# A change to a kernel

A Trainium2 kernel in raw Bass. Each change is traced through the code before it is run; then its result is given, and at the end why.

## The inputs

From the reference program:

~~~python
kernel_name = 'mk_decoder_preln_d2_seqx_r8_96b17c'
~~~

The reference program's inputs, by name, type and shape:

~~~text
x: float32 [4, 512, 128]
ctx_1024: float32 [4, 32, 128]
mask_1xSxS2_ff0: float32 [1, 512, 32]
mask_BxS2_bf0: bool [4, 32]
L0_attn_W_in: float32 [128, 4096]
L0_attn_b_in: float32 [4096]
L0_attn_W_out: float32 [1024, 128]
L0_attn_b_out: float32 [128]
L0_xattn_kernel_q: float32 [1, 1, 128, 128]
L0_xattn_kernel_k: float32 [1, 1, 128, 128]
L0_xattn_kernel_v: float32 [1, 1, 128, 128]
L0_xattn_bias_q: float32 [128]
L0_xattn_bias_k: float32 [128]
L0_xattn_bias_v: float32 [128]
L0_ffn_q_w: float32 [128, 128]
L0_ffn_q_b: float32 [128]
L0_ffn_k_w: float32 [128, 64]
L0_ffn_k_b: float32 [64]
L0_ffn_v_w: float32 [128, 64]
L0_ffn_v_b: float32 [64]
L0_ffn_o_w: float32 [128, 128]
L0_ffn_o_b: float32 [128]
L0_ffn_router_w: float32 [128, 8]
L0_ffn_router_b: float32 [8]
L0_ffn_w1: float32 [8, 128, 256]
L0_ffn_b1: float32 [8, 256]
L0_ffn_w2: float32 [8, 256, 128]
L0_ffn_b2: float32 [8, 128]
L1_attn_wq: float32 [128, 1024]
L1_attn_wk: float32 [128, 1024]
L1_attn_wv: float32 [128, 1024]
L1_attn_wo: float32 [1024, 128]
L1_attn_q_norm_w: float32 [1024]
L1_attn_k_norm_w: float32 [1024]
L1_xattn_Wq: float32 [128, 128]
L1_xattn_bq: float32 [128]
L1_xattn_Wkv: float32 [128, 256]
L1_xattn_bkv: float32 [256]
L1_xattn_Wout: float32 [128, 128]
L1_xattn_bout: float32 [128]
L1_ffn_w_gate: float32 [352, 128]
L1_ffn_w_up: float32 [352, 128]
L1_ffn_w_down: float32 [128, 352]
~~~

## The kernel

This version passes the check below. Parts that the changes do not touch are left out, as marked.

~~~python
from contextlib import ExitStack
import numpy as np
import concourse.bass as bass
from concourse import mybir
P = 128
B = 4
S = 512
QT = S // P
CK = 32
BANK = 512
BANKS = 8
H0, E0 = 16, 64
PAIRS = H0 // 2
UNITS = B * PAIRS
EPS0 = 1e-4
HC, KPH, HDC = 16, 4, 8
GROUPS = HC // 4
WINS = B * GROUPS
CSTEPS = 8 * WINS
CLAG = 11
PT_SLOTS = 12
NE, FE = 8, 256
HD1 = 8
WINDOW = 16
NEG = -1e9
TILES1 = [(0, 128, 0, 0), (128, 112, 112, 1), (240, 112, 224, 1), (352, 112, 336, 1), (464, 48, 384, 2)]
HX, DX = 16, 8
FI = 352
FCH = [(0, 128), (128, 128), (256, 96)]
BLK = 16
ALU = mybir.AluOpType
ACT = mybir.ActivationFunctionType
AX = mybir.AxisListType
F32 = mybir.dt.float32
BF16 = mybir.dt.bfloat16
U32 = mybir.dt.uint32
U8 = mybir.dt.uint8
def constant_columns():
    cols = {}
    part = np.arange(P)
    cols["ident"] = np.eye(P)
    half = part // E0
    cols["pairsum"] = (half[:, None] == half[None, :]).astype(np.float32)
    cols["ones"] = np.ones((P, P))
    row, head = part % 32, part // 32
    term = row // KPH
    q_part = np.array([0, 0, 1, 0, 2, 1, 0, 0])[term]
    k_part = np.array([0, 1, 0, 2, 0, 1, 0, 0])[term]
    for name, which in (("q", q_part), ("k", k_part)):
        cols[f"{name}_drops_high"] = (which >= 1).astype(np.float32)[:, None]
        cols[f"{name}_drops_mid"] = (which == 2).astype(np.float32)[:, None]
    piece = part % 32
    cols["piece_drops_high"] = (piece >= 1).astype(np.float32)[:, None]
    cols["piece_drops_mid"] = (piece == 2).astype(np.float32)[:, None]
    cols["is_piece"] = (piece < 3).astype(np.float32)[:, None]
# ... lines 56 to 66 stand in the diff
    slopes = (2.0 ** (-8.0 / HD1)) ** np.arange(HD1)
    out = np.zeros((3, P, HD1, P), np.float32)
    for kind, off in enumerate((0, 16, 80)):
        rel = np.arange(P)[None, :] - off - np.arange(P)[:, None]
        for h in range(HD1):
            out[kind, :, h, :] = np.where((rel > 0) | (rel < -WINDOW), NEG, slopes[h] * rel)
    return out.transpose(1, 0, 2, 3).reshape(P, -1)
def constant_places():
    at, places = 0, {}
    for name, a in constant_columns().items():
        places[name] = (at, a.shape[1])
        at += a.shape[1]
    return places, at
NORMS = [(0, b) for b in range(B)] + [(1, 0), (1, 1), (2, 0), (1, 2), (2, 1), (2, 2), (1, 3), (2, 3)]
NORMS += [(k, b) for k in (3, 4, 5) for b in range(B)]
STREAM = [(0, 0), (0, 1), (1, 0), (0, 2), (1, 1), (1, 2), (0, 3), (1, 3)]
STREAM += [(k, b) for k in (2, 3, 4) for b in range(B)]
def norm_no(k, b):
    return NORMS.index((k, b)) + 1
def stream_no(k, b):
    return STREAM.index((k, b)) + 1
def after_batch(u, units_after):
    b, p = divmod(u - units_after - 1, PAIRS)
    return b - 1 if p == 0 and 1 <= b < B else None
EARLY = UNITS - 2
def first_norm(u, units_after):
    b = u - units_after + 1
    return b if 1 <= b < B else None
TAIL = {"scores2": 1, "values0": 2, "gated30": 5,  "sums31": 6, "logits2": 12, "gated31": 13, "out2": 14, "add2": 15,
        "pieces": 15, "rstd22": 16, "add3": 16, "rstd13": 18, "normal22": 18, "turn22": 19, "normal13": 20, "turn13": 21,
        "queries3": 24, "scores3": 27, "logits3": 30, "out3": 33, "add33": 34, "rstd23": 35, "normal23": 37, "turn23": 38}
FOLD = {"turn": 36, "router": 40}
BIAS_WINDOWS = range(4, 8)
UP_WINDOWS = range(8, 12)
def out_key(v):
    return ("out0b", B - 1) if v >= EARLY else ("out0", v // PAIRS)
def closes(v):
    return v % PAIRS == PAIRS - 1 or v == EARLY - 1
def open_pieces(v):
    return sum(not closes(i) for i in range(v + 1))
def ln_job(k, b, pool):
    return [(("ln", k, b), 1, [("xt_ready", norm_no(k, b))], pool)]
def cross_queries_job(b, pool):
    return [(("xq", b), 1, [("xq_sb", b + 1)], pool)]
def cross_scores_job(b, pool):
    return [(("xs", b), 1, [("xs_relu", b + 1)], pool)]
def cross_out_job(b, pool):
    return [(("xo", b), 1, [("x_new", stream_no(1, b))], pool)]
def weighted_values_job(u, pool):
    return [(("PV", u), 1, [("h_done", u + 1)], pool)]
def row_sums_job(u, pool):
    return [(("RS", u), 1, [("rs_log", u + 1)], pool)]
def ahead(u):
    return [v for v in ((1, 2) if u == 0 else (u + 2,)) if v < UNITS]
def psum_jobs():
    jobs = []
    jobs += ln_job(0, 0, "A")
    jobs += [(("tb", 0), 1, [("bias_cols", 1)], "A")]
    def project_pair(u):
        return [(("K", u), 1, [("k_sb", u + 1), ("ksq", u + 1)], "A"), (("Q", u), 1, [("mq_scaled", u + 1), ("qsq", u + 1)], "A")]
    def project_values_and_gates(u):
        return [(("V", u), 1, [("v_sb", u + 1)], "A"), (("G", u), 1, [("g_sb", u + 1)], "A")]
    def query_norms(u):
        return [(("q2", u), 1, [("q2_sb", u + 1)], "A")]
    def key_norms(u):
        return [(("k2", u), 1, [("k2_sb", u + 1)], "A")]
    def scores(u, half):
# ... lines 134 to 320 left out
def stage_e_jobs():
# ... lines 322 to 324 left out
    def scores(n, pool):
        return [(("eS", n), 1, [("e_biased", n + 1)], pool)]
# ... lines 327 to 380 left out
    at = {name: 0 for name in POOLS}
# ... lines 382 to 395 left out
def decoder_kernel(nc, a, out):
    places, n_consts = constant_places()
    placed = place_jobs(psum_jobs())
    with ExitStack() as ctx:
# ... lines 400 to 402 left out
        def sem(name):
            if name not in sems:
                sems[name] = ctx.enter_context(nc.semaphore(name))
            return sems[name]
        PS = ctx.enter_context(nc.psum_tensor("PS", [P, BANKS, BANK], F32))
# ... lines 408 to 415 left out
        def const(name):
            at, n = places[name]
            return C[:, at:at + n]
        ident = const("ident")
# ... lines 420 to 442 left out
        WQ = sb("WQ", [P, 2, H0, E0])
        WKVG = sb("WKVG", [P, 3, H0, E0])
# ... lines 445 to 459 left out
        W2 = sb("W2", [P, NE, 2, P])
# ... lines 461 to 464 left out
        def carve(at, shape, dt=F32):
            n = int(np.prod(shape))
# ... lines 467 to 475 left out
        D, at = carve(0, [2, QT, 2, S])
        MQ, at = carve(at, [2, S])
        SK, at = carve(at, [2, S])
        KSQ, at = carve(at, [S])
        VA, at = carve(at, [3, QT, P])
        GA, at = carve(at, [3, S])
        QX, at = carve(at, [S])
        RR, at = carve(at, [S])
        GR, at = carve(at, [S])
        K2, at = carve(at, [2, QT, 2])
        WPAIR, at = carve(at, [2, S])
        WSUM, at = carve(at, [2, 2, S])
        HT, at = carve(at, [3, S])
        MT, at = carve(at, [S])
        xqT, at = carve(at, [S])
        xkT, at = carve(at, [P])
        xv, at = carve(at, [P])
        xtmp, at = carve(at, [P])
        LT, at = carve(at, [S])
        WX, at = carve(at, [2, GROUPS, P])
        V32, at = carve(at, [2, S])
        HI, at = carve(at, [2, S], BF16)
        R1, at = carve(at, [2, S])
        MSK = R1[:, 0].rearrange("p (t d) -> p t d", t=QT)
        MID, at = carve(at, [2, S], BF16)
        STK, at = carve(at, [4, 2, S], BF16)
        NMX, at = carve(at, [2, QT, 4])
        RMX, at = carve(at, [QT, 4])
        TMX, at = carve(at, [2, QT, P], BF16)
        RCP, at = carve(at, [QT, 4])
        VC0, at = carve(at, [QT, HC, 32])
        PT = [carve(k, [2, S])[0] for k in (0, 1024, 2048, 3072, 8192, 9216, 4096, 5120, 6144, 7168, 10240, 11264)]
        assert len(PT) == PT_SLOTS
        STKQ, at = carve(30900, [2, S], BF16)
# ... lines 510 to 513 left out
        AOS, at = carve(12288, [2, S])
        at += S
        AOTOK, at = carve(at, [2, QT, HC * KPH])
        VC1, at = carve(15392, [QT, HC, 32])
# ... lines 518 to 522 left out
        W1F, at = carve(18560, [NE, P])
        OWT, at = carve(at, [64])
        RWF, at = carve(at, [NE])
        RBF, at = carve(at, [NE])
        BN1, at = carve(at, [2 * NE])
        OBB, at = carve(at, [P])
        LOGITS, at = carve(at, [B * QT, NE])
        assert at <= 19984
        at = 0
        ROUTER = {}
        for name in ("shifted", "exp", "is_top", "first", "without_first", "second", "chosen", "weights",
                     "probs", "ranked", "combine"):
            ROUTER[name], at = carve(at, [B * QT, NE])
        TOKEN = {}
        for name in ("max", "sum", "sum_inv", "top", "rank", "weight_sum", "weight_sum_eps", "weight_inv"):
            TOKEN[name], at = carve(at, [B * QT])
        WQT, at = carve(at, [3, 3 * P])
        W_SCRATCH = []
        for shape in ([4, 32], [FI], [FI], [FI]):
            t, at = carve(at, shape)
            W_SCRATCH.append(t)
        WT = []
        for _ in range(2):
            t, at = carve(at, [8, P])
            WT.append(t)
        CT, at = carve(at, [B, S])
        assert at <= 8192
        ACC, at = carve(8192, [2, S])
        TMP, at = carve(at, [2, S])
        H1, at = carve(at, [2, 2, S])
        assert at <= 12288
        flat_q = WQ[:].rearrange("p a h e -> p (a h e)")
        flat_kvg = WKVG[:].rearrange("p k h e -> p (k h e)")
        R1Q = flat_q[:, 1024:1536]
        HIQ = flat_q[:, 1536:1792].bitcast(BF16)
        MIDQ = flat_q[:, 1792:2048].bitcast(BF16)
        WQK1 = [flat_q[:, 0:1024], flat_q[:, 1024:2048]]
        WV1 = flat_kvg[:, 0:1024]
        WO1 = flat_kvg[:, 1024:2048].rearrange("p (h d) -> p h d", h=HD1)
        MQK1 = flat_q[:, 0:1024]
        NVO1 = flat_kvg[:, 0:1024]
        WVT, _ = carve(20480, [8, P])
        WTS, _ = carve(21504, [8, P])
        W8, _ = carve(22528, [8])
        GM = flat_kvg[:, 2048:2304].rearrange("p (m d) -> p m d", m=2)
        WGU = flat_kvg[:, 2304:2304 + 2 * FI].rearrange("p (i n) -> p i n", i=2)
        WD = Wout[:, 0:3, :]
        QT1, at = carve(0, [HD1, S])
        OT1, at = carve(at, [S])
        KTOK, _ = carve(at, [2, 3, P])
        at += 4 * HD1 * P
        ZT, _ = carve(20480, [2, HD1, S])
        SM, at = carve(at, [3, HD1, P])
        PT1, at = carve(at, [2, HD1, P])
        XQK, at = carve(at, [2, 2, S])
        YM, at = carve(at, [2, QT, P])
        NM1, at = carve(at, [3, HD1])
        SUM1, at = carve(at, [3, HD1])
        RC1, at = carve(at, [3, HD1])
        SS = sb("SS", [P, B, 2, QT])
        RL = sb("RL", [P, B, 2, QT])
        RMS = sb("RMS", [P, B, 2, QT])
        BM, at = carve(at, [3, HD1, P])
        ZY = BV[:].rearrange("p h e -> p (h e)").rearrange("p (m t d) -> p m t d", m=2, t=QT)
        flat_w1 = W1[:].rearrange("p e f -> p (e f)")
        EW = {}
        at = 0
        for name, n in (("q", P), ("k", P), ("v", P), ("out", P), ("bias_v", P), ("bias_out", P)):
            EW[name] = flat_w1[:, at:at + n]
            at += n
        MK8 = sb("MK8", [P, B * CK], U8)
        MB = BXV[:].rearrange("p (b c) -> p b c", b=B)
# ... lines 595 to 603 stand in the diff
        QTX, at = carve(28672, [B, S])
        NME, at = carve(at, [2, HX])
        SUE, at = carve(at, [3, HX])
        RCE, at = carve(at, [3, HX])
        assert at <= 30848
        X_SCRATCH = [[], []]
        at = 8704
        for shape in ([4, 2 * FI // BLK], [2 * FI], [2 * FI], [2 * FI]):
            t, at = carve(at, shape)
            X_SCRATCH[0].append(t)
        assert at <= 13824
        X_SCRATCH[1].append(carve(17000, [4, 2 * FI // BLK])[0])
        for k in (13824, 17352, 18760):
            X_SCRATCH[1].append(carve(k, [2 * FI])[0])
        YQ, at = carve(20480, [2, QT, P])
        XQT, at = carve(at, [B, S])
        SG, at = carve(at, [2, 2, FI])
        HF, at = carve(at, [2, FI])
        HQ, at = carve(at, [2, 2, FI])
        HQT, at = carve(at, [2, 2, 3 * P])
        assert at <= 28672
        for name in ("d_weights_in", "bias_in", "e_weights_in", "gram_turned", "gram", "zy", "ss", "r_log",
                     "r_rms", "ym", "xqk", "d_q", "d_k", "d_biased", "d_keys", "d_z_low", "d_z_high", "d_max", "d_exp", "d_norm", "d_pt",
                     "d_ot", "folded_weights", "folded_values", "folded_scores", "e_k", "e_v4", "e_vx", "e_kx", "e_ctx4", "e_q", "e_biased", "e_shift", "e_max",
                     "f_rounded", "f_added", "e_exp", "e_rc", "e_p", "e_pt", "e_o", "xb4", "mask_bias",
                     "f_weights_in", "f_wq", "f_w", "f_yq", "f_x", "f_silu", "f_h", "f_hq", "f_ht", "x_final"):
            sem(name)
        for name in ("expand_rows_in", "expand_cols", "expanded", "c_init", "c_v", "c_v32", "c_high",
                     "c_rest", "c_mid", "c_stack", "c_max", "c_tmx", "c_qm", "c_exp",
                     "c_aos", "c_ao", "c_aot", "fold_turned", "fold_router", "folded_up", "fold_bias", "fold_ones", "r_logits", "r_shift", "r_exp", "r_comb", "r_ct",
                     "h1_ready", "acc_set", "weighed", "summed", "cw_in", "row_set", "xy", "x_part", "out_piece"):
            sem(name)
        for b in range(B):
            sem(f"x_in{b}")
        for name in ("bv_in", "cols_in", "win_first_in", "out_done", "consts_in", "win_in", "rows_in",
                     "bcast_in", "xw_in", "identb_ready", "pieces_set", "bias_cols", "ln_stats", "ln_log", "ln_rstd", "ln_y",
                     "xt_ready", "dve_chain", "mq_scaled", "mq_squared", "k_sb", "ksq", "v_sb", "g_sb",
                     "qsq", "q2_sb", "q_high", "q_rest", "q_mid", "q_stack", "k2_sb", "guarded", "rooted", "logged", "w_ready", "w_paired", "w_summed", "rs_log",
                     "rs_inv", "gr", "h_done", "x_biased", "x_new", "mask_sb", "xk_sb", "xv_sum", "xv_sb",
                     "xq_sb", "xs_relu", "logits"):
            sem(name)
        block = ctx.enter_context(nc.Block())
        def early(i, steps_after):
            b, e = divmod(i - steps_after, NE)
            return b - 1 if e == 0 and 1 <= b < B else None
        def turn_biases(pe, begin, done):
            pe.wait_ge(sem("expand_rows_in"), 16 * 48)
            o = begin(("tb", 2))
            for i in range(2 * GROUPS):
                mm = pe.transpose(o[:, i:i + 1], QKROW[:, i, :], ident[0:1, 0:1])
            done(mm, ("tb", 2))
        def project_values(pe, begin, done, b):
            pe.wait_ge(sem("cw_in"), 160)
            pe.wait_ge(sem("xt_ready"), norm_no(2, b))
            o = begin(("cV", b))
            for kt in range(QT):
                mm = pe.matmul(o[:, kt * 64:kt * 64 + 64], XT[:, b, kt * P:(kt + 1) * P], VW[:],
                               start=True, stop=True)
            done(mm, ("cV", b))
        def prepare_heads(pe, begin, done, w):
            b, g = divmod(w, GROUPS)
            pe.wait_ge(sem("expanded"), 2)
            pe.wait_ge(sem("xt_ready"), norm_no(2, b))
            o = begin(("cQK", w))
            for side in range(2):
                mm = pe.matmul(o[:, side, :], WX[:, side, g, :], XT[:, b], start=True, stop=True)
            done(mm, ("cQK", w))
        def tensor_c(pe, begin, done, ln_turn, tail):
# ... lines 672 to 675 left out
            def maxima(n, j):
# ... lines 677 to 680 left out
                r = slice(32 * (2 * pair + j), 32 * (2 * pair + j) + 32)
                done(pe.matmul(begin(("cS", n, j)), STK[r, w % 4, 0, t * P:(t + 1) * P], STK[r, w % 4, 1, :],
                               start=True, stop=True), ("cS", n, j))
            def fold_biases(o, part):
                c = NCOL["L0_ffn_o_b"]
                for i in range(4):
                    e, half = divmod(4 * part + i, 2)
                    pe.matmul(o[:, i:i + 1], W1[:, e, half * P:(half + 1) * P], BN[:, c:c + 1], start=True, stop=True)
            def fold_up(o, part):
                for i in range(2):
                    e = 2 * part + i
# ... lines 692 to 705 left out
            def shifted(n):
# ... lines 707 to 711 left out
                for j in range(2):
                    r = slice(32 * (2 * pair + j), 32 * (2 * pair + j) + 32)
# ... lines 714 to 813 left out
            def up(i):
                b, e = divmod(i, NE)
                for c in range(2):
                    r = slice(64 * c, 64 * c + 64)
# ... lines 818 to 821 left out
            for i in range(B * NE):
# ... lines 823 to 841 left out
                for t in range(QT):
                    for c in range(2):
                        mm = pe.matmul(o[:, t * P:(t + 1) * P], H1[:, i % 2, c, t * P:(t + 1) * P], W2[:, e, c, :],
# ... lines 845 to 934 left out
        def expand_weights(dve, link):
# ... lines 936 to 939 left out
            for side, src in enumerate((QW.rearrange("p (h c) -> p h c", c=HDC)[:, :, 0:KPH],
                                        KW.rearrange("p (h c) -> p h c", c=KPH))):
                dst = WX[:, side].rearrange("p g (j r) -> p (g j) r", r=32)[:, :, 0:6 * KPH]
                dve.tensor_copy(dst.rearrange("p h (t c) -> p h t c", c=KPH),
                                src.unsqueeze(2).to_broadcast([P, HC, 6, KPH])).then_inc(sem("expanded"), 1)
        def vector_c(dve, link, stats, normalize, tail):
# ... lines 946 to 964 left out
            def split_maxima(w):
                dve.wait_ge(sem("c_max"), 16 * w + 16)
                part = [TMX[:, w % 2].rearrange("p t (j r) -> p t j r", r=32)[:, :, :, 24 + k] for k in range(3)]
                link(dve.tensor_copy(part[0], NMX[:, w % 2]))
                link(dve.tensor_tensor(RMX, NMX[:, w % 2], part[0], ALU.subtract))
                link(dve.tensor_copy(part[1], RMX))
                dve.tensor_tensor(part[2], RMX, part[1], ALU.subtract).then_inc(sem("c_tmx"), 1)
# ... lines 972 to 985 left out
            def back(w):
# ... lines 987 to 992 left out
                for t in range(QT):
                    ins = dve.tensor_tensor(
                        AOTOK[:, b % 2, t, g * 16:g * 16 + 16].rearrange("p (j c) -> p j c", c=KPH), o[:, t, :, 0:KPH],
                        RCP[:, t, :].unsqueeze(2).to_broadcast([P, 4, KPH]), ALU.mult)
                ins.then_inc(sem("c_ao"), 1)
            def router_logits(b):
                full(dve, ("rt", b))
                dve.wait_ge(sem("fold_router"), 1)
                dve.tensor_tensor(LOGITS[:, b * QT:(b + 1) * QT, :],
                                  bank(("rt", b))[:, 0:QT * NE].rearrange("p (n e) -> p n e", e=NE),
                                  RBF.unsqueeze(1).to_broadcast([P, QT, NE]), ALU.add).then_inc(sem("r_logits"), 1)
            for n in range(CSTEPS + 21):
# ... lines 1005 to 1009 left out
                if n == FOLD["turn"]:
                    dve.wait_ge(sem("x_new"), stream_no(0, B - 1))
                    c = NCOL["L0_ffn_o_b"]
                    dve.tensor_scalar(OBB, const("ones"), BN[:, c:c + 1], None, ALU.mult).then_inc(sem("fold_ones"), 1)
# ... lines 1014 to 1030 left out
            bc = lambda t: t.unsqueeze(2).to_broadcast([P, B * QT, NE])
# ... lines 1032 to 1040 left out
            link(dve.tensor_tensor(ROUTER["probs"], PR, bc(TOKEN["sum_inv"]), ALU.mult))
            turn = const("turn").unsqueeze(1).to_broadcast([P, B * QT, NE])
            def largest(p, one_hot):
                link(dve.tensor_reduce(TOKEN["top"], p, AX.X, ALU.max))
                link(dve.tensor_tensor(EQ, p, bc(TOKEN["top"]), ALU.is_equal))
                link(dve.tensor_tensor(ROUTER["ranked"], EQ, turn, ALU.mult))
# ... lines 1047 to 1049 left out
            link(dve.scalar_tensor_tensor(out=P2, in0=O1, scalar=-2.0, in1=ROUTER["probs"], op0=ALU.mult, op1=ALU.add))
            largest(P2, O2)
            link(dve.tensor_tensor(SEL, O1, O2, ALU.add))
            link(dve.tensor_tensor(WG, SEL, ROUTER["probs"], ALU.mult))
# ... lines 1054 to 1056 left out
            dve.tensor_tensor(CMB, WG, bc(TOKEN["weight_inv"]), ALU.mult).then_inc(sem("r_comb"), 1)
            dve.wait_ge(sem("r_comb"), 1)
            cq, ck = NCOL["L1_attn_q_norm_w"], NCOL["L1_attn_k_norm_w"]
            link(dve.tensor_tensor(W8, BN[:, cq:cq + HD1], BN[:, ck:ck + HD1], ALU.mult))
            dve.wait_ge(sem("gram_turned"), 2)
            dve.tensor_tensor(WTS, WT[0], W8.unsqueeze(2).to_broadcast([P, HD1, P]), ALU.mult
# ... lines 1063 to 1067 left out
            for i in range(B * NE):
# ... lines 1069 to 1088 left out
                dve.tensor_tensor(TMP[:, i % 2].rearrange("p (t d) -> p t d", t=QT),
                                  bank(("h2", i)).rearrange("p (t d) -> p t d", t=QT),
                                  CMB[:, b * QT:(b + 1) * QT, e].unsqueeze(2).to_broadcast([P, QT, P]),
                                  ALU.mult).then_inc(sem("weighed"), 1)
                if e == NE - 1:
                    dve.wait_ge(sem("summed"), i + 1)
                    dve.wait_ge(sem("xy"), b + 1)
                    dve.scalar_tensor_tensor(out=X[:, b], in0=ACC[:, b % 2].rearrange("p (t d) -> p t d", t=QT),
                                             scalar=0.3, in1=X[:, b], op0=ALU.mult, op1=ALU.add).then_inc(sem("x_new"), 1)
        def stack(pool, w):
            pool.wait_ge(sem("c_v32"), 2 * w + 2)
            for side, name in enumerate("qk"):
                pool.tensor_scalar(HI[:, side], V32[:, side], const(name + "_drops_high"), 0.0, ALU.mult, ALU.add
# ... lines 1102 to 1105 left out
            for side, name in enumerate("qk"):
                pool.tensor_scalar(MID[:, side], R1[:, side], const(name + "_drops_mid"), 0.0, ALU.mult, ALU.add
# ... lines 1108 to 1155 left out
        def tensor_d(pe, begin, done, ln_turn):
# ... lines 1157 to 1202 left out
            def project_out(b, part):
                q0, q1, tiles = PARTS1[part]
                for name in ("d_z_low", "d_z_high"):
                    pe.wait_ge(sem(name), len(TILES1) * b + tiles)
                o = begin(("dO", b)) if part == 0 else bank(("dO", b))
                for h in range(HD1):
                    mm = pe.matmul(o[:, q0:q1], NVO1[:, h * P:(h + 1) * P], ZT[:, b % 2, h, q0:q1],
                                   start=part == 0 and h == 0, stop=part == 1 and h == HD1 - 1)
                if part == 1:
# ... lines 1212 to 1268 left out
        def rms(act, b):
            act.wait_ge(sem("ss"), b + 1)
            act.activation(RL[:, b], SS[:, b], ACT.Ln, scale=1.0 / (HD1 * P), bias=const("eps_rms")
# ... lines 1272 to 1274 left out
        def context_keys(act):
            full(act, ("eK", 0))
            c = NCOL["L1_xattn_bkv"]
            act.activation(KTX.rearrange("p b j -> p (b j)"), bank(("eK", 0))[:, 0:P], ACT.Identity,
                           bias=BN[:, c:c + 1]).then_inc(sem("e_k"), 1)
        def queries_out(act, b):
            full(act, ("eQ", b))
            c = NCOL["L1_xattn_bq"]
            act.activation(QTX[:, b], bank(("eQ", b)), ACT.Identity, bias=BN[:, c:c + 1]).then_inc(sem("e_q"), 1)
# ... lines 1284 to 1373 left out
        def squared_norms(dve, b):
            for m in range(2):
# ... lines 1376 to 1378 left out
                dve.tensor_tensor(ZY[:, m], Y[:, b], bank(("z", b, m)).rearrange("p (t d) -> p t d", t=QT),
                                  ALU.mult).then_inc(sem("zy"), 1)
            dve.wait_ge(sem("zy"), 2 * b + 2)
            dve.tensor_reduce(SS[:, b], ZY, AX.X, ALU.add).then_inc(sem("ss"), 1)
        def context_masks(dve, link):
            link(dve.tensor_copy(MB[:].rearrange("p b j -> p (b j)"), MK8[:]))
            dve.tensor_scalar(MB[:], MB[:], -3e38, 10.0, ALU.mult, ALU.mult).then_inc(sem("mask_bias"), 1)
        def context_values(dve):
            full(dve, ("eV", 0))
            dve.tensor_tensor(V4, bank(("eV", 0)).rearrange("p (b d) -> p b d", b=B),
                              EW["bias_v"].unsqueeze(1).to_broadcast([P, B, P]), ALU.add).then_inc(sem("e_v4"), 1)
        def vector_d(dve, link, stats, normalize, add_to_stream):
            stats(3, B - 1)
            def scale_y(b):
                dve.wait_ge(sem("r_rms"), b + 1)
                for m in range(2):
                    if b:
                        full(dve, ("yt", b - 1, m))
                    dve.tensor_tensor(YM[:, m], Y[:, b], RMS[:, b, m].unsqueeze(2).to_broadcast([P, QT, P]),
                                      ALU.mult).then_inc(sem("ym"), 1)
            def start(n):
# ... lines 1400 to 1409 left out
                    dve.wait_ge(sem("bias_in"), 16)
                if n >= 3:
                    full(dve, ("dT", n - 3))
                dve.scalar_tensor_tensor(out=SM[0:nq, n % 3].rearrange("p h c -> p (h c)"),
                                         in0=bank(("dS", n))[0:nq].rearrange("p k c -> p (k c)"), scalar=SCALE1,
                                         in1=BM[0:nq, kind].rearrange("p h c -> p (h c)"),
                                         op0=ALU.mult, op1=ALU.add).then_inc(sem("d_biased"), 1)
                dve.wait_ge(sem("d_biased"), n + 1)
                dve.tensor_reduce(NM1[0:nq, n % 3], SM[0:nq, n % 3], AX.X, ALU.max, negate=True).then_inc(sem("d_max"), 1)
            def z_out(n):
                b, ti = divmod(n, len(TILES1))
                q0, nq = TILES1[ti][0:2]
                full(dve, ("dZ", n))
                if b >= 2:
                    full(dve, ("dO", b - 2))
                dve.tensor_copy(ZT[:, b % 2, 4:8, q0:q0 + nq], bank(("dZ", n))[:, 1, 0:4 * nq].rearrange("p (h q) -> p h q", h=4)
                                ).then_inc(sem("d_z_high"), 1)
            def weights(n):
                nq = TILES1[n % len(TILES1)][1]
                dve.wait_ge(sem("d_exp"), HD1 * (n + 1))
                link(dve.reciprocal(RC1[0:nq, n % 3], SUM1[0:nq, n % 3]))
                dve.tensor_tensor(SM[0:nq, n % 3], SM[0:nq, n % 3],
                                  RC1[0:nq, n % 3].unsqueeze(2).to_broadcast([nq, HD1, P]), ALU.mult).then_inc(sem("d_norm"), 1)
            scale_y(0)
            normalize(3, B - 1)
            start(0)
            squared_norms(dve, B - 1)
            start(1)
            for n in range(BODY1):
                weights(n)
                if stats_next(n - 2) is not None:
                    normalize(4, stats_next(n - 2))
                start(n + 2)
                if n:
                    z_out(n - 1)
                if stats_next(n) is not None:
                    add_to_stream(3, stats_next(n), ("out1", stats_next(n)))
                    stats(4, stats_next(n))
                if n == CONTEXT_AT:
                    context_masks(dve, link)
                    context_values(dve)
            def tail(s):
                b = B - 1
                if s == ETAIL["weigh18"]:
                    weights(BODY1)
                    z_out(BODY1 - 1)
                if s == ETAIL["weigh19"]:
                    weights(BODY1 + 1)
                    normalize(4, b - 1)
                    z_out(BODY1)
                if s == ETAIL["weigh_end"] + 1:
                    z_out(BODY1 + 1)
                if s == ETAIL["turn_out"]:
                    add_to_stream(3, b, ("out1", b))
                    stats(4, b)
                if s == ETAIL["normal"]:
                    normalize(4, b)
            return tail
        STEPS = B * QT
        SCALEX = float(DX ** -0.5)
        def tensor_e(pe, begin, done, d_tail):
            def turn_quantized(b):
                pe.wait_ge(sem("f_yq"), b + 1)
                o = begin(("fX", b))
                for t in range(QT):
                    mm = pe.transpose(o[:, t * P:(t + 1) * P], YQ[:, b % 2, t, :], ident)
                done(mm, ("fX", b))
# ... lines 1477 to 1492 stand in the diff
                o = begin(("eX", b))
                for k in range(QT):
                    mm = pe.matmul(o[:, k * P:(k + 1) * P], OTE[:, b % 2, k * P:(k + 1) * P], EW["out"], start=True, stop=True)
                done(mm, ("eX", b))
            for n in range(2):
                scores(n)
            for s in range(STEPS + 2):
                d_tail(s)
                for n in scores_at(s):
                    scores(n)
                if s < 2:
                    continue
                n = s - 2
                b, t = divmod(n, QT)
                pe.wait_ge(sem("e_p"), n + 1)
                o = begin(("eT", n))
                p = SE[n % 7].rearrange("p h j -> p (h j)")
                for g in range(4):
                    mm = pe.transpose(o[:, g * P:(g + 1) * P], p[:, g * P:(g + 1) * P], ident)
                done(mm, ("eT", n))
                if t == 0 and b:
                    values(b - 1)
                if t == 1 and b:
                    project_out(b - 1)
                if t == 0 and b >= 2:
                    turn_quantized(b - 2)
            pe.wait_ge(sem("f_w"), 3)
            gate_and_up(pe, begin, done, 0)
            values(B - 1)
            project_out(B - 1)
            turn_quantized(B - 2)
        def scalar_e(act, rstd, d_tail):
            def turned(n):
                b, t = divmod(n, QT)
                full(act, ("eT", n))
                act.copy(PTE[:, b % 2, :, t * P:(t + 1) * P], bank(("eT", n)).rearrange("p (g q) -> p g q", g=4)
                         ).then_inc(sem("e_pt"), 1)
            def out_copy(b):
                full(act, ("eO", b))
                act.copy(OTE[:, b % 2], bank(("eO", b))).then_inc(sem("e_o"), 1)
            for n in range(STEPS + 3):
                b, t = divmod(n, QT)
                d_tail(n)
                if t == 1 and b >= 2:
                    rstd(5, b - 2)
                if n < STEPS:
                    act.wait_ge(sem("e_shift"), n + 1)
                    act.activation(SE[n % 7], SE[n % 7], ACT.Exp).then_inc(sem("e_exp"), 1)
                if n == STEPS + 2:
                    silu(act, 0)
                if n >= 3:
                    turned(n - 3)
                if t == 3 and 1 <= b < B:
                    out_copy(b - 1)
                if t == 3 and b >= 2:
                    quantized_out(act, b - 2)
            out_copy(B - 1)
            quantized_out(act, B - 2)
        def quantized_out(act, b):
            full(act, ("fX", b))
            act.copy(XQT[:, b], bank(("fX", b))).then_inc(sem("f_x"), 1)
        def vector_e(dve, link, stats, normalize, add_to_stream, d_tail):
            dve.wait_ge(sem("mask_bias"), 1)
            def shift(n):
                b, t = divmod(n, QT)
                full(dve, ("eS", n))
                if n >= 7:
                    full(dve, ("eT", n - 7))
                if n >= 2:
                    dve.wait_ge(sem("e_shift"), n - 1)
                dve.scalar_tensor_tensor(out=SE[n % 7], in0=bank(("eS", n)).rearrange("p (h j) -> p h j", h=HX),
                                         scalar=SCALEX, in1=MB[:, b].unsqueeze(1).to_broadcast([P, HX, CK]),
                                         op0=ALU.mult, op1=ALU.add).then_inc(sem("e_biased"), 1)
                dve.wait_ge(sem("e_biased"), n + 1)
                dve.tensor_reduce(NME[:, n % 2], SE[n % 7], AX.X, ALU.max).then_inc(sem("e_max"), 1)
            def sums(n):
                dve.wait_ge(sem("e_exp"), n + 1)
                if n >= 3:
                    dve.wait_ge(sem("e_p"), n - 2)
                link(dve.tensor_reduce(SUE[:, n % 3], SE[n % 7], AX.X, ALU.add))
                dve.reciprocal(RCE[:, n % 3], SUE[:, n % 3]).then_inc(sem("e_rc"), 1)
            for n in range(STEPS + 2):
                b, t = divmod(n, QT)
                if n < STEPS:
                    shift(n)
                if n >= 2:
                    sums(n - 2)
                d_tail(n)
                if b >= 2 and t == 0:
                    dve.wait_ge(sem("xb4"), b - 1)
                    add_to_stream(4, b - 2, ("eX", b - 2))
                    stats(5, b - 2)
                if b >= 2 and t == 1:
                    normalize(5, b - 2)
                if b >= 2 and t == 2:
                    quantize_y(dve, link, b - 2)
            quantize_y(dve, link, B - 2)
            hidden(dve, link, 0, None)
            dve.wait_ge(sem("xb4"), B)
            add_to_stream(4, B - 1, ("eX", B - 1))
            stats(5, B - 1)
        def quantize_y(dve, link, b, last=0):
            dve.wait_ge(sem("ln_y"), norm_no(5, b))
            if b:
                dve.wait_ge(sem("f_yq"), b)
            if b >= 2:
                full(dve, ("fX", b - 2))
            quantize(dve, link, X_SCRATCH[1], P, Y[:, b].rearrange("p t d -> p (t d)"), S, YQ[:, b % 2].rearrange("p t d -> p (t d)"), "f_yq", last)
        def pool_e(pool):
            pool.tensor_copy(CT4.rearrange("p b (r j) -> p b r j", r=4),
# ... lines 1603 to 1615 stand in the diff
                pool.tensor_tensor(X[:, b], X[:, b], EW["bias_out"].unsqueeze(1).to_broadcast([P, QT, P]),
                                   ALU.add).then_inc(sem("xb4"), 1)
            for b in range(B - 2):
                add_bias(b)
            def normalized(n):
                pool.wait_ge(sem("e_rc"), n + 1)
                pool.tensor_tensor(SE[n % 7], SE[n % 7], RCE[:, n % 3].unsqueeze(2).to_broadcast([P, HX, CK]),
                                   ALU.mult).then_inc(sem("e_p"), 1)
            for n in range(STEPS + 2):
                if n < STEPS:
                    pool.wait_ge(sem("e_max"), n + 1)
                    pool.tensor_tensor(SE[n % 7], SE[n % 7], NME[:, n % 2].unsqueeze(2).to_broadcast([P, HX, CK]),
                                       ALU.subtract).then_inc(sem("e_shift"), 1)
                if n >= 2:
                    normalized(n - 2)
                if n == ETAIL["weigh_end"]:
                    add_bias(B - 2)
                if n == ETAIL["queries3"]:
                    add_bias(B - 1)
            for n in range(STEPSF):
                scratch = X_SCRATCH[n % 2]
                pool.wait_ge(sem("f_added"), n + 1)
                pool.tensor_tensor(scratch[3], scratch[3], scratch[2], ALU.subtract).then_inc(sem("f_rounded"), 1)
                pool.wait_ge(sem("f_rounded"), n + 1)
                if n >= 2:
                    full(pool, ("fT", n - 2))
                scales = scratch[0][:, 1, 0:2 * FI // BLK].unsqueeze(2).to_broadcast([P, 2 * FI // BLK, BLK])
                by = lambda t: t.rearrange("p (k i) -> p k i", i=BLK)
                pool.tensor_tensor(by(HQ[:, n % 2].rearrange("p t n -> p (t n)")), by(scratch[3]), scales, ALU.mult
                                   ).then_inc(sem("f_hq"), 1)
        def quantize(dve, link, scratch, rows, src, n, dst, name, last=0):
            blocks = n // BLK
            r = slice(0, rows)
            amax, sc, rc = (scratch[0][r, k, 0:blocks] for k in range(3))
            by = lambda t: t[r, 0:n].rearrange("p (k i) -> p k i", i=BLK)
            wide = lambda t: t.unsqueeze(2).to_broadcast([rows, blocks, BLK])
            v = src.rearrange("p (k i) -> p k i", i=BLK)
            A, M, T = (t[r, 0:n] for t in scratch[1:4])
            link(dve.tensor_reduce(amax, v, AX.X, ALU.max, apply_absolute_value=True))
            if last:
                dve.wait_ge(sem("f_hq"), last)
            link(dve.tensor_scalar(sc, amax, float(np.float32(1 / 6)), 1e-12, ALU.mult, ALU.max))
            link(dve.reciprocal(rc, sc))
            link(dve.scalar_tensor_tensor(out=by(scratch[1]), in0=v, scalar=1.0 - 2.0 ** -24, in1=wide(rc),
                                          op0=ALU.mult, op1=ALU.mult))
            link(dve.tensor_scalar(M.bitcast(U32), A.bitcast(U32), 0x7F800000, None, ALU.bitwise_and))
            link(dve.tensor_scalar(M, M, 1.0, 3.0 * 2.0 ** 21, ALU.max, ALU.mult))
            added = dve.tensor_tensor(T, A, M, ALU.add)
            if dst is None:
                added.then_inc(sem(name), 1)
                return
            link(added)
            link(dve.tensor_tensor(T, T, M, ALU.subtract))
            dve.tensor_tensor(dst.rearrange("p (k i) -> p k i", i=BLK), by(scratch[3]), wide(sc), ALU.mult
                              ).then_inc(sem(name), 1)
        STEPSF = B * QT // 2
        def gate_and_up(pe, begin, done, n):
            b, t = divmod(2 * n, QT)
            pe.wait_ge(sem("f_x"), b + 1)
            for i, key in enumerate(("fG", "fU")):
                o = begin((key, n))
                for j in range(2):
                    mm = pe.matmul(o[:, j, 0:FI], XQT[:, b, (t + j) * P:(t + j + 1) * P], WGU[:, i, :], start=True, stop=True)
                done(mm, (key, n))
        def tensor_f(pe, begin, done):
            def down(n):
                pe.wait_ge(sem("f_ht"), n + 1)
# ... lines 1683 to 1727 left out
        def hidden(dve, link, n, add):
# ... lines 1729 to 1732 left out
            dve.tensor_tensor(HF, SG[:, n % 2], bank(("fU", n))[:, :, 0:FI], ALU.mult).then_inc(sem("f_h"), 1)
# ... lines 1734 to 1754 left out
        def _(sp):
# ... lines 1756 to 1763 left out
            for heads, name in ((slice(0, 2), "win_first_in"), (slice(2, 4), "win_next_in"), (slice(4, H0), "win_in")):
# ... lines 1765 to 1783 left out
            for b in range(B):
                sp.dma_start(MSK[:, :, b * CK:(b + 1) * CK],
                             a["mask_1xSxS2_ff0"][0].rearrange("(t p) s -> p t s", p=P)).then_inc(sem("xw_in"), 16)
            for t, src in ((QW, a["L0_ffn_q_w"]), (KW, a["L0_ffn_k_w"]), (VW, a["L0_ffn_v_w"]), (OW, a["L0_ffn_o_w"]),
# ... lines 1788 to 1790 left out
                           (W2, a["L0_ffn_w2"].rearrange("e (c f) d -> f e c d", f=P))):
# ... lines 1792 to 1826 left out
        def _(pe):
# ... lines 1828 to 1833 left out
            def done(mm, key):
                mm.then_inc(full_sem[placed[key][0]], 1)
# ... lines 1836 to 1863 left out
            def query_norms(u):
                pe.wait_ge(sem("qsq"), u + 1)
                o = begin(("q2", u))
                done(pe.matmul(o, const("pairsum"), QSQ, start=True, stop=True), ("q2", u))
            def key_norms(u):
                pe.wait_ge(sem("ksq"), u + 1)
                o = begin(("k2", u))
                for kt in range(QT):
                    mm = pe.matmul(o[:, kt * P:(kt + 1) * P], KSQ[:, kt * P:(kt + 1) * P], const("pairsum"),
                                   start=True, stop=True)
                done(mm, ("k2", u))
            def scores(u, half):
# ... lines 1876 to 1880 left out
                for c in range(4 * half, 4 * half + 4):
                    g = slice(32 * (2 * (c % 2) + c // 2 % 2), 32 * (2 * (c % 2) + c // 2 % 2) + 32)
                    banks[c] = begin(("S", u, c))
                    pe.matmul(banks[c], PIECES[g, :], STKQ[g, u % 2, :], start=True, stop=False)
                for c in range(4 * half, 4 * half + 4):
                    kt, hd = divmod(c, 2)
                    r = slice(64 * hd, 64 * hd + 64)
# ... lines 1888 to 1899 left out
            def row_sums(u):
                pe.wait_ge(sem("w_summed"), u + 1)
                o = begin(("RS", u))
                for hd in range(2):
                    mm = pe.matmul(o[hd * 64:hd * 64 + 64, :], const("ones")[:, 0:64], WSUM[:, u % 2, hd, :],
# ... lines 1905 to 1922 left out
            def cross_scores(b):
# ... lines 1924 to 1926 left out
                done(pe.matmul(o[b * CK:(b + 1) * CK, :], xkT[:, b * CK:(b + 1) * CK], xqT,
                               start=True, stop=True), ("xs", b))
            def cross_out(b):
# ... lines 1930 to 1932 left out
                r = slice(b * CK, (b + 1) * CK)
# ... lines 1934 to 2036 left out
        def _(act):
            def rstd(k, b, eps="eps_ln"):
                act.wait_ge(sem("ln_stats"), norm_no(k, b))
                act.activation(RSTD[:, b, 0], MV[:, b, :, 1], ACT.Ln, bias=const(eps)).then_inc(sem("ln_log"), 1)
# ... lines 2041 to 2050 left out
            def weights(u):
                act.preload_act_table_set("natural_log_exp_and_others")
                for half in range(2):
                    act.wait_ge(sem("rooted"), 2 * u + half + 1)
                    act.activation(chunk(u, half), chunk(u, half), ACT.Ln, bias=const("eps_w")).then_inc(sem("logged"), 1)
# ... lines 2056 to 2061 left out
            def row_sums(u):
# ... lines 2063 to 2065 left out
                act.activation(RR, bank(("RS", u)), ACT.Ln, bias=const("eps_w")).then_inc(sem("rs_log"), 1)
# ... lines 2067 to 2101 left out
            def cross_scores_out(b):
                full(act, ("xs", b))
                r = slice(b * CK, (b + 1) * CK)
                act.activation(LT[r, :], bank(("xs", b))[r, :], ACT.Relu,
                               scale=float(1 / np.sqrt(P))).then_inc(sem("xs_relu"), 1)
# ... lines 2107 to 2138 left out
        def _(dve):
# ... lines 2140 to 2155 left out
            def normalize(k, b):
                dve.wait_ge(sem("ln_rstd"), norm_no(k, b))
                dve.wait_ge(sem("ln_stats"), norm_no(k, b))
                for t in range(QT):
                    ins = dve.tensor_scalar(normal_rows(k, b)[:, t, :], X[:, b, t, :], MV[:, b, t, 0:1],
                                            RSTD[:, b, 1, t:t + 1], ALU.subtract, ALU.mult)
                ins.then_inc(sem("ln_y"), 1)
            def evacuate_pair(u):
# ... lines 2164 to 2168 left out
                dve.tensor_scalar(MQ[:, u % 2, :], bank(("Q", u)), BQP[:, p:p + 1], -2.0, ALU.add, ALU.mult
                                  ).then_inc(sem("mq_scaled"), 1)
                dve.wait_ge(sem("k_sb"), u + 1)
                dve.scalar_tensor_tensor(out=KSQ, in0=bank(("K", u)), scalar=BKP[:, p:p + 1], in1=SK[:, u % 2, :],
                                         op0=ALU.add, op1=ALU.mult).then_inc(sem("ksq"), 1)
                dve.wait_ge(sem("mq_scaled"), u + 1)
                dve.scalar_tensor_tensor(out=QSQ, in0=bank(("Q", u)), scalar=BQP[:, p:p + 1], in1=MQ[:, u % 2, :],
                                         op0=ALU.add, op1=ALU.mult).then_inc(sem("qsq"), 1)
            def evacuate_values(u):
                p = u % PAIRS
                full(dve, ("V", u))
                dve.tensor_tensor(VA[:, u % 3], bank(("V", u)).rearrange("p (k e) -> p k e", k=QT),
                                  BV[:, 2 * p:2 * p + 2, :].rearrange("p h e -> p (h e)").unsqueeze(1)
                                  .to_broadcast([P, QT, P]), ALU.add).then_inc(sem("v_sb"), 1)
            def query_norms(u):
# ... lines 2184 to 2186 left out
                dve.tensor_scalar(QX, bank(("q2", u)), -0.5, None, ALU.mult).then_inc(sem("q2_sb"), 1)
# ... lines 2188 to 2206 left out
                dve.tensor_scalar(D[:, u % 2, kt, hd, :], bank(("S", u, c)), K2[:, u % 2, kt, hd:hd + 1], 1e-30,
                                  ALU.add, ALU.max).then_inc(sem("guarded"), 1)
            def gated(u):
# ... lines 2210 to 2216 left out
                dve.tensor_tensor(HT[:, u % 3, :], bank(("PV", u)), GR, ALU.mult).then_inc(sem("h_done"), 1)
# ... lines 2218 to 2221 left out
            def cross_logits(b):
                r = slice(b * CK, (b + 1) * CK)
# ... lines 2224 to 2240 left out
            for hd in range(2):
                r = slice(hd * 64, hd * 64 + 64)
# ... lines 2243 to 2246 left out
            dve.tensor_scalar(PIECES[:], const("ones"), const("is_piece"), None, ALU.mult).then_inc(sem("pieces_set"), 1)
# ... lines 2248 to 2329 left out
        def _(pool):
# ... lines 2331 to 2345 left out
            def split_norms(u):
# ... lines 2347 to 2349 left out
                pool.tensor_scalar(HIQ, QX, const("piece_drops_high"), 0.0, ALU.mult, ALU.add).then_inc(sem("q_high"), 1)
# ... lines 2351 to 2355 left out
                pool.tensor_scalar(MIDQ, R1Q, const("piece_drops_mid"), 0.0, ALU.mult, ALU.add).then_inc(sem("q_mid"), 1)
# ... lines 2357 to 2360 left out
            def scale_gates(u):
# ... lines 2362 to 2365 left out
                pool.tensor_tensor(GR, GA[:, u % 3, :], RR, ALU.mult).then_inc(sem("gr"), 1)
            split_norms(0)
            split_norms(1)
            def add_bias(b):
                pool.wait_ge(sem("ln_y"), norm_no(0, b))
                pool.tensor_tensor(X[:, b], X[:, b], Bout[:].unsqueeze(1).to_broadcast([P, QT, P]),
# ... lines 2372 to 2391 left out
def kernel(**inputs):
# ... lines 2393 to 2398 left out
    given["consts"] = _np.concatenate([c.astype(_np.float32) for c in constant_columns().values()], axis=1)
# ... lines 2400 to 2405 left out
    result = nc.dram_tensor("out_0_dram", (B, S, P), _mybir.dt.float32, kind="ExternalOutput").ap()
# ... lines 2407 to 2409 left out
~~~

## The check

Each version is built for the chip and then run in the instruction-level simulator with its race detector on. The run must end, and the outputs must be finite and agree with the reference within bounds. A version can fail by a data race, a semaphore race, a deadlock, NaN or inf, wrong values, a read of memory that it has not written, or a refusal by the build. The simulator fills memory that was never written with NaN and refuses most reads of bytes that still belong to an earlier tile.

## Change 1, to the kernel above

~~~diff
--- before.py
+++ after.py
@@ -56,11 +56,11 @@
     cols["eps_w"] = np.full((P, 1), EPS0)
     cols["eps_ln"] = np.full((P, 1), 1e-5)
     cols["eps_rms"] = np.full((P, 1), 1e-6)
-    cols["xhead"] = (part[:, None] // DX == np.arange(HX)[None, :]).astype(np.float32)
+    cols["xhead"] = (part[:, None] // DX % 4 == np.arange(4)[None, :]).astype(np.float32)
     vmask = np.zeros((P, 4, P))
     for g in range(4):
         vmask[:, g, :] = (part[None, :] // DX == (4 * g + head)[:, None])
-    cols["vhead"] = vmask.reshape(P, -1)
+    cols["vhead"] = (part[:, None] // CK == np.arange(4 * DX)[None, :] // DX).astype(np.float32)
     cols["turn"] = np.tile(np.arange(NE, 0, -1)[None, :], (P, 1))
     return cols
 def window_bias():
@@ -595,9 +595,8 @@
         KTX = flat_w1[:, 768:896].rearrange("p (b j) -> p b j", b=B)
         CT4 = flat_w1[:, 896:1408].rearrange("p (b j) -> p b j", b=B)
         V4 = flat_w1[:, 1408:1920].rearrange("p (b d) -> p b d", b=B)
-        KX = W2[:].rearrange("p e c d -> p (e c d)").rearrange("p (b h j) -> p b h j", b=B, h=HX)
-        VX = [t.rearrange("p (g d) -> p g d", g=4) for t in (flat_q[:, 1024:1536], flat_q[:, 1536:2048],
-                                                             flat_kvg[:, 1024:1536], flat_kvg[:, 1536:2048])]
+        KX = flat_kvg[:, 1024:1536].rearrange("p (b h j) -> p b h j", b=B, h=4)
+        VX = flat_q[:, 1024:1536].rearrange("p (b d) -> p b d", b=B)
         PTE, _ = carve(0, [2, 4, S])
         SE = [carve(k, [HX, CK])[0] for k in (5376, 5888, 6400, 6912, 7424, 7936, 30848)]
         OTE, _ = carve(15872, [2, S])
@@ -1477,16 +1476,20 @@
             def scores(n):
                 b, t = divmod(n, QT)
                 pe.wait_ge(sem("e_q"), b + 1)
-                pe.wait_ge(sem("e_kx"), b + 1)
+                pe.wait_ge(sem("e_kx"), 1)
                 o = begin(("eS", n))
-                done(pe.matmul(o, QTX[:, b, t * P:(t + 1) * P], KX[:, b].rearrange("p h j -> p (h j)"), start=True, stop=True),
-                     ("eS", n))
+                for g in range(4):
+                    r = slice(32 * g, 32 * g + 32)
+                    mm = pe.matmul(o[:, g * P:(g + 1) * P], QTX[r, b, t * P:(t + 1) * P], KX[r, b].rearrange("p h j -> p (h j)"),
+                                   start=True, stop=True)
+                done(mm, ("eS", n))
             def values(b):
                 pe.wait_ge(sem("e_pt"), QT * (b + 1))
-                pe.wait_ge(sem("e_vx"), b + 1)
+                pe.wait_ge(sem("e_vx"), 1)
                 o = begin(("eO", b))
                 for g in range(4):
-                    mm = pe.matmul(o, VX[b][:, g, :], PTE[:, b % 2, g, :], start=g == 0, stop=g == 3)
+                    r = slice(32 * g, 32 * g + 32)
+                    mm = pe.matmul(o[r, :], VX[:, b, r], PTE[:, b % 2, g, :], start=True, stop=True)
                 done(mm, ("eO", b))
             def project_out(b):
                 pe.wait_ge(sem("e_o"), b + 1)
@@ -1603,13 +1606,13 @@
                              CTXT[:].rearrange("p (b j) -> p b j", b=B).unsqueeze(2).to_broadcast([P, B, 4, CK])
                              ).then_inc(sem("e_ctx4"), 1)
             pool.wait_ge(sem("e_k"), 1)
-            for b in range(B):
-                pool.tensor_tensor(KX[:, b], KTX[:, b].unsqueeze(1).to_broadcast([P, HX, CK]),
-                                   const("xhead").unsqueeze(2).to_broadcast([P, HX, CK]), ALU.mult).then_inc(sem("e_kx"), 1)
+            pool.tensor_tensor(KX, KTX.unsqueeze(2).to_broadcast([P, B, 4, CK]),
+                               const("xhead").unsqueeze(1).unsqueeze(3).to_broadcast([P, B, 4, CK]), ALU.mult
+                               ).then_inc(sem("e_kx"), 1)
             pool.wait_ge(sem("e_v4"), 1)
-            for b in range(B):
-                pool.tensor_tensor(VX[b], V4[:, b].unsqueeze(1).to_broadcast([P, 4, P]),
-                                   const("vhead").rearrange("p (g c) -> p g c", g=4), ALU.mult).then_inc(sem("e_vx"), 1)
+            pool.tensor_tensor(VX.rearrange("p b (g c) -> p (b g) c", g=4),
+                               V4.rearrange("p b (g c) -> p (b g) c", g=4),
+                               const("vhead").unsqueeze(1).to_broadcast([P, 4 * B, 4 * DX]), ALU.mult).then_inc(sem("e_vx"), 1)
             pool.wait_ge(sem("e_weights_in"), 16 * 6)
             def add_bias(b):
                 pool.wait_ge(sem("ln_y"), norm_no(4, b))
~~~

### Trace

1. The diff, in order.
 - `xhead` shrinks from [P,16] to [P,4], and `vhead` from [P,512] to [P,32]. `places` and the concatenated consts follow.
 - `KX` moves from `W2` (2048 columns) to `flat_kvg[:, 1024:1536]` as [P,4,4,32]. `VX` becomes `flat_q[:, 1024:1536]` as [P,4,128].
 - `scores(n)` replaces one K=128, N=512 matmul by four K=32, N=128 matmuls in the bank of `("eS", n)`, and waits for `e_kx` at 1.
 - `values(b)` replaces four accumulating matmuls by four M=32 matmuls into `o[r, :]` of the bank of `("eO", b)`, and waits for `e_vx` at 1.
 - `pool_e` replaces four plus four writes by one write of `KX` and one of `VX`, each with one increment.

2. Constants. `part[:, None] // DX % 4` evaluates as `(part // 8) % 4` and is compared with 0..3: partition 0 gives 0, partition 40 gives 5 % 4 = 1, partition 127 gives 15 % 4 = 3. `part // 32 == arange(32) // 8` has shape [128,32]. `constant_places()` takes widths from the arrays themselves, and the consts tensor concatenates the same arrays in the same order. `head` is still used by the now unused `vmask`. Nothing misaligned here.

3. Pool shapes. `KTX` is [P,4,32]; `unsqueeze(2)` gives [P,4,1,32], which broadcasts to [P,4,4,32]. `xhead` [P,4] becomes [P,1,4,1] and broadcasts to the same shape. `KX` holds 4*4*32 = 512 columns, exactly 1024:1536. For `VX`, `p b (g c) -> p (b g) c` is [P,16,32], `V4` has the same shape, and `vhead` becomes [P,1,32] and then [P,16,32]. All operands are in SBUF, which GPSIMD may access. The elementwise op reads no partition of another core.

4. Are the score values right? Query partition d belongs to head d // 8. With g = 2, `r` is partitions 64..95, heads 8..11. `KX[r, b]` at column j keeps the partitions where (d // 8) % 4 = j, that is head 8 + j. The product lands in `o[:, 256:384]`, whose columns are heads 8..11 by 32 keys. The old layout `p (h j)` with h = 16 is the same. At g = 0 columns 0:128 carry heads 0..3, at g = 3 columns 384:512 carry heads 12..15. Values agree.

5. Are the output values right? `PTE[:, b % 2, g]` has partition = 32*(head within the group) + key. `CT4` repeats the context four times, so `V4` has each key row on all four quadrants. `VX[:, b, r]` keeps partition p where p // 32 == (d % 32) // 8. Output partition d = 32g + i then sums over the keys of head 4g + i // 8 only. Previously the other g contributed zeros. Every quadrant of `o` is written once with `start=True`, and they are disjoint: each clear covers bank × own quadrant, so none clears another. K is 128 with different output start partitions, hence four column tiles in one bank. The Trainium skill's PSUM page quotes the vendor that different column tiles may access one bank at the same time. That half closes.

6. Semaphores. One increment brings `e_kx` to 1 after all four batches are written, and `scores(0)` through `scores(15)` each wait for 1. `values(0..3)` wait for `e_vx` at 1, also one write of all batches. Old thresholds b + 1 up to 4 would hang; they are gone from both printed readers. No missing increment.

7. Reused bytes. `flat_q[:, 1024:1536]` was already `VX[0]`, and its write still follows the `e_v4` wait. `flat_kvg[:, 1024:1536]` was `VX[2]`, written after `e_v4`; it is now written after only `e_k`. Could `WO1` on those columns still be read? `WO1` feeds the fold whose result, `NVO1`, sits in `flat_kvg[:, 0:1024]`, away from these. `e_k` comes from ACT after the matmul `("eK", 0)` on PE, and `MATMUL`s complete in program order, so PE reads of `WO1` issued before it are finished. The place of `("eK", 0)` in `tensor_d` is left out, so this stays a lesser doubt. `WGU` begins at 2304 and `GM` at 2048, both outside.

8. Back to the PSUM side of `scores`. Trip g = 0 reads partitions 0..31 of `QTX` and `KX`, row tile 0; g = 1 reads 32..63, row tile 32; g = 2 and 3 use row tiles 64 and 96. Each `QTX[r, b, t*P:(t+1)*P]` has 128 columns, so each output covers all four PSUM quadrants. `o` is a single 2 KiB bank: its N=512 was one old matmul. Thus four different row tiles write columns 0:128, 128:256, 256:384 and 384:512 of the same bank × quadrants.

9. Does anything separate them? The four are issued back to back with no wait, and only the last carries `done(mm, ("eS", n))`. The Trainium skill's TensorE page states that matmuls on different row groups run concurrently with starts about 4 ns apart, although starts and ends stay in program order. With 128 columns each, all four are in flight together. Program order of completion therefore does not keep the streams apart. The skill's PSUM page says different row tiles may not access one bank at the same time, that software must order them, and that the collision was measured at 4 or more fp32 columns per matmul. Disjoint columns do not help.

10. Is this a pattern that the base already has? Its K=32 score matmuls in `scores(u, half)` take a fresh `begin(("S", u, c))` for each c, with row groups 0, 64, 32, 96 going to distinct keys. `maxima` likewise does `begin(("cS", n, j))` for each j. Neither printed place puts two 32-row tiles of one burst into one bank. The change does it on n = 0, on n = 7, and on n = 15.

11. Weighing. Layout, masks, counts and shapes hold. The moved `KX` is a small unresolved risk because of hidden placement. The row-tile writes of step 8 conflict from the first `scores(0)` on any schedule, so the forecast is a PSUM bank conflict between TensorE writes. The remaining uncertainty is whether the detector treats two same-engine writes to disjoint columns as a conflict; if it does not, the values come out right.

Verdict before the run: it fails with a data race (chance of passing: 35 in 100).

### Result

The version failed with a data race.

~~~text
PsumBankConflict: PSUM bank conflict (core 0): PE WRITE(PS) and the earlier PE WRITE(PS) both use PSUM bank 4, partitions 0-31, and nothing orders them: the earlier instruction is PE instruction #3415 and engine PE is only synchronized with PE instructions through #3406. PSUM collision: two Tensor Engine matmuls from different row tiles (stationary operands at SBUF partitions 0 and 32, tiling mode 32x128) write the same PSUM bank quadrant (partitions 0-127 and 0-127) without ordering. The PE array runs different row tiles of one tiling mode concurrently; on trn2 this is NRT error 1004 (PSUM_COLLISION) at 4 or more fp32 columns per matmul and silently wrong sums at 1-2 columns.
Prior Instruction I-5708 :  PE Matmult wait:S[d_z_high]>=17 out=[dt.float32@PS_set+2048:[[4096, 128], [1, 128]]] in=[dt.float32@WKVG_set+1024:[[3072, 32], [1, 128]], dt.float32@ARENA_set+28672:[[31412, 32], [1, 128]]] start_tensor_calc=True stop_tensor_calc=True tile_size=(32, 128) tile_position=(0, 0) 
Current Instruction I-5709 :  PE Matmult out=[dt.float32@PS_set+2176:[[4096, 128], [1, 128]]] in=[dt.float32@WKVG_set+99328:[[3072, 32], [1, 128]], dt.float32@ARENA_set+1033856:[[31412, 32], [1, 128]]] start_tensor_calc=True stop_tensor_calc=True tile_size=(32, 128) tile_position=(32, 0) 
~~~

## Trying a fix

Steps 8 and 9 found this: PE instructions I-5708 and I-5709 are trips g = 0 and g = 1 of `scores(0)`, tile positions (0, 0) and (32, 0), both in bank 4. A repair can make each later row tile wait for its predecessor's completion; `e_kx` can count it.

~~~diff
--- before.py
+++ after.py
@@ -1477,8 +1477,11 @@
                 b, t = divmod(n, QT)
                 pe.wait_ge(sem("e_q"), b + 1)
-                pe.wait_ge(sem("e_kx"), 1)
+                pe.wait_ge(sem("e_kx"), 3 * n + 1)
                 o = begin(("eS", n))
                 for g in range(4):
                     r = slice(32 * g, 32 * g + 32)
+                    if g:
+                        mm.then_inc(sem("e_kx"), 1)
+                        pe.wait_ge(sem("e_kx"), 3 * n + g + 1)
                     mm = pe.matmul(o[:, g * P:(g + 1) * P], QTX[r, b, t * P:(t + 1) * P], KX[r, b].rearrange("p h j -> p (h j)"),
                                    start=True, stop=True)
~~~

Each of the three waits inside `scores(n)` sees the previous matmul complete, so no two row tiles share the bank in flight. The count is 1 from `pool_e` plus 3 per earlier call, reaching 49 after `scores(15)`, and the last matmul keeps its single `done`. The count assumes ascending n from the left-out `scores_at`, which is likely. The column tiles in `values` use disjoint quadrants. The early write of `KX` over `WO1` remains a small risk. Chance of passing: 87 in 100.

The patched version passed the check.

The run confirms that the waits cure the fault: within a call, each later row tile starts after its predecessor has completed. The patched version was not run on a chip. It gives up the overlap of the four row tiles, which one bank per tile, as in the base's `scores(u, half)`, would allow. So waits are one repair, not the only one that the rule permits. The forecast guessed at `scores_at`; an order other than ascending would hang on these counts, so the pass bears it out. No other printed place needs the mend.

## Why change 1 failed

The rule that decides the case is in the message and on the Trainium skill's PSUM page: different row tiles may not write one bank's quadrant at the same time, disjoint columns included. Before the change, one K=128 matmul wrote the whole bank of `("eS", n)`, so there was a single row tile.

The fault is real on a chip too: the page reports error 1004 at 4 or more fp32 columns per matmul, and here there are 128.

The trace in hindsight. The forecast was right. Steps 8 and 9 decided it.

Step 11's doubt whether disjoint columns on one engine count is settled: between different row tiles of one tiling mode, in one bank and quadrant and without ordering, they do. The patched version keeps the compact `KX`, its single write and the column-tiled `values` of step 5, so the values of steps 4 and 5 agree with the reference within the bounds.

Step 7 rests on left-out lines for the place of `("eK", 0)`. The patched version writes `KX` to `flat_kvg[:, 1024:1536]` after `e_k` and ran to the end with no race reported, so the check bears out that placement.

To carry over. When a K=128 matmul is split into row tiles on trn2, check that no two slices of one tiling mode at different stationary start partitions write the same PSUM bank and quadrant without ordering, even at disjoint columns. Slicing the output partitions at full K makes column tiles, which may share a bank.
